# Rescheduling of the per-row-group epilogue, the late-mix jobs and the weight-matmul lag in the hand-synchronised two-layer GNN kernel

A Trainium2 kernel in raw Bass, reviewed for correctness before it was run.

## The reference

~~~python
import numpy as np
import jax
import jax.numpy as jnp
def _softmax(x, axis=-1):
    return jax.nn.softmax(x, axis=axis)
def _gelu(x):
    return jax.nn.gelu(x, approximate=True)
def _silu(x):
    return jax.nn.silu(x)
def _sigmoid(x):
    return jax.nn.sigmoid(x)
def _layernorm(x, axis=-1, eps=1e-05):
    m = jnp.mean(x, axis=axis, keepdims=True)
    v = jnp.var(x, axis=axis, keepdims=True)
    return (x - m) / jnp.sqrt(v + eps)
def _scatter_add(tgt, idx, src, axis=0):
    return tgt.at[idx].add(src)
def _segment_sum(src, seg, n):
    return jax.ops.segment_sum(src, seg, n)
kernel_name = 'mk_adj_preln_d2_adj_r2_e70964'
def setup_inputs(seed: int=0):
    np.random.seed(seed)
    _w = jnp.asarray
    def _rec_inputs():
        import jax
        import jax.numpy as jnp
        _gk = jax.random.key(seed)
        x = -0.0005207 + 1.001 * jax.random.normal(jax.random.fold_in(_gk, 1), (4096, 128), jnp.float32)
        _a = jax.random.bernoulli(jax.random.fold_in(_gk, 2), 0.00195312, (4096, 4096))
        _a = jnp.logical_or(_a, jnp.swapaxes(_a, -1, -2))
        _a = jnp.logical_or(_a, jnp.eye(4096, dtype=bool))
        _af = _a.astype(jnp.float32)
        _af = _af * jax.random.uniform(jax.random.fold_in(_gk, 3), (4096, 4096), jnp.float32, 0.05, 2.05)
        adj = _af
        return (x, adj)
    x, adj = _rec_inputs()
    def _L0_gnn_setup():
        import jax, jax.numpy as jnp
        import numpy as np
        N = 4096
        D = 128
        CUTOFF = 1.0
        MU = 1.0
        SIGMA = 0.5
        def sensitivity(r, mu, sigma):
            return jnp.exp(-(1.0 / r - 1.0 / mu) ** 2 / (2.0 * sigma * sigma))
        key = jax.random.key(seed)
        k_z, k_d, k_w = jax.random.split(key, 3)
        z = jax.random.normal(k_z, (N, D), dtype=jnp.float32)
        dist_matrix = jax.random.uniform(k_d, (N, N), dtype=jnp.float32) * 2.0 + 0.05
        W = jax.random.normal(k_w, (D, D), dtype=jnp.float32)
        B = jnp.zeros((D,), dtype=jnp.float32)
        return {'z': z, 'dist_matrix': dist_matrix, 'W': W, 'B': B}
    _L0_gnn_all = _L0_gnn_setup()
    _L0_gnn_in = {k: v for k, v in _L0_gnn_all.items() if k in ('W', 'B')}
    del _L0_gnn_all
    def _L1_gnn_setup():
        import jax, jax.numpy as jnp
        import numpy as np
        N = 4096
        D_IN = 128
        D_OUT = 128
        key = jax.random.key(seed)
        k1, k2, k3 = jax.random.split(key, 3)
        x = jax.random.normal(k1, (N, D_IN), dtype=jnp.float32)
        adj = jax.random.uniform(k2, (N, N), dtype=jnp.float32)
        W = jax.random.normal(k3, (D_OUT, D_IN), dtype=jnp.float32) * (1.0 / np.sqrt(D_IN))
        return {'x': x, 'adj': adj, 'W': W}
    _L1_gnn_all = _L1_gnn_setup()
    _L1_gnn_in = {k: v for k, v in _L1_gnn_all.items() if k in ('W',)}
    del _L1_gnn_all
    return {'x': x, 'adj': adj, 'L0_gnn_W': _L0_gnn_in['W'], 'L0_gnn_B': _L0_gnn_in['B'], 'L1_gnn_W': _L1_gnn_in['W']}
def reference(x, adj, L0_gnn_W, L0_gnn_B, L1_gnn_W):
    import jax
    import jax.numpy as jnp
    def _L0_gnn_ref(z, dist_matrix, W, B):
        import jax, jax.numpy as jnp
        import numpy as np
        N = 4096
        D = 128
        CUTOFF = 1.0
        MU = 1.0
        SIGMA = 0.5
        def sensitivity(r, mu, sigma):
            return jnp.exp(-(1.0 / r - 1.0 / mu) ** 2 / (2.0 * sigma * sigma))
        msg = z @ W + B
        sens = sensitivity(dist_matrix, MU, SIGMA)
        weights = jnp.where(dist_matrix < CUTOFF, sens, 0.0)
        return weights @ msg
    def _L1_gnn_ref(x, adj, W):
        import jax, jax.numpy as jnp
        import numpy as np
        N = 4096
        D_IN = 128
        D_OUT = 128
        A_hat = adj + jnp.eye(adj.shape[0], dtype=adj.dtype)
        d_inv_sqrt = jnp.sum(A_hat, axis=1) ** (-0.5)
        A_norm = d_inv_sqrt[:, None] * A_hat * d_inv_sqrt[None, :]
        support = x @ W.T
        out = A_norm @ support
        return jax.nn.relu(out)
    h = jnp.maximum(_layernorm(x, axis=-1), 0.0)
    x = x + _L0_gnn_ref(h, adj, L0_gnn_W, L0_gnn_B)
    h = jnp.maximum(_layernorm(x, axis=-1), 0.0)
    x = x + _L1_gnn_ref(h, adj, L1_gnn_W)
    return x
_drawn_inputs = setup_inputs
def setup_inputs(seed=0):
    import zlib
    import numpy as np
    out = dict(_drawn_inputs(seed))
    spreads = {'L0_gnn_B': (0.0, 0.435)}
    factors = {}
    for name, (base, spread) in spreads.items():
        noise = np.random.default_rng([zlib.crc32(name.encode()), seed]).standard_normal(out[name].shape)
        drawn = base * np.exp(spread * noise) if base else spread * noise
        out[name] = jnp.asarray(drawn.astype(out[name].dtype))
    for name, factor in factors.items():
        out[name] = (out[name] * factor).astype(out[name].dtype)
    return out
~~~

## The kernel before

This version passed the check below.

~~~python
from contextlib import ExitStack
import concourse.bass as bass
from concourse import mybir
P = 128
F32 = mybir.dt.float32
ALU = mybir.AluOpType
ACT = mybir.ActivationFunctionType
AX_X = mybir.AxisListType.X
EPS = 1e-5
CUTOFF = 1.0
LN_GUARD = 2.0 ** -30
G = 8
C4 = 4
Q = 4
B = 32
T = 4
RAW, KEPT, WTS, LATE = 3, 4, 5, 3
LAG = 3
PAIRS = G * C4
UNITS = 2 * PAIRS
ORDER = [[0, 1, 2, 3, 4, 5, 6, 7]]
for turn_row in range(1, G):
    young = turn_row - 1
    ORDER.append([c for c in range(G) if c // 2 != young // 2] + [young ^ 1, young])
def col(u):
    return ORDER[u // G][u % G]
def at_once(u):
    return col(u) < u // G
def spills(u):
    return col(u) >= u // G and (u // G, col(u)) != (G - 1, G - 1)
def spill_count(u):
    return sum(spills(v) for v in range(u % KEPT, u + 1, KEPT))
def once_count(u):
    return sum(at_once(v) for v in range(u + 1))
JOBS = {17: [(0, 0)], 25: [(0, 1)], 28: [(1, 1)],
        33: [(0, 2)], 35: [(1, 2)], 38: [(2, 2)],
        41: [(0, 3)], 43: [(1, 3)], 45: [(2, 3)], 47: [(3, 3)],
        48: [(0, 4)], 49: [(1, 4)], 51: [(2, 4)], 53: [(3, 4)], 55: [(4, 4)],
        56: [(1, 5)], 57: [(2, 5)], 59: [(3, 5)], 61: [(4, 5)], 63: [(5, 5)]}
TAIL = [(2, 6), (3, 6), (4, 6), (5, 6), (6, 6), (0, 5), (0, 6), (1, 6),
        (2, 7), (3, 7), (4, 7), (5, 7), (6, 7), (7, 7), (0, 7), (1, 7)]
IN_TURN = [job for u in sorted(JOBS) for job in JOBS[u]]
LOADED = IN_TURN + [job for job in TAIL if job != (G - 1, G - 1)]
ENDS = [r for r, c in TAIL if c == G - 1]
PE_SUMS = 3
def squared_by_dve(u):
    return u < PE_SUMS * G and u % 2 == 1
def dve_squares(u):
    return sum(squared_by_dve(v) for v in range(u + 1))
def act_squares(u):
    return sum(not squared_by_dve(v) for v in range(u + 1))
def first_job(u):
    return sum(len(JOBS[v]) for v in JOBS if v < u)
def late_slot(j):
    if j < len(IN_TURN):
        return j % LATE
    tail = [(len(IN_TURN) + i) % LATE for i in range(LATE)] + [LATE + i for i in range(2 * RAW)]
    return tail[(j - len(IN_TURN)) % len(tail)]
def slot_before(j):
    return max((i for i in range(j) if late_slot(i) == late_slot(j)), default=None)
def slot_count(j):
    return sum(late_slot(i) == late_slot(j) for i in range(j + 1))
def build(nc, x, adj, w0, b0, w1, out):
    N, D = x.shape
    NT = N // P
    ROWS = N // G
    W = N // (C4 * Q)
    ctx = ExitStack()
    with ctx:
        def sb(name, shape):
            return ctx.enter_context(nc.sbuf_tensor(name, shape, F32))
        def ps(name, shape):
            return ctx.enter_context(nc.psum_tensor(name, shape, F32))
        def sem(name):
            return ctx.enter_context(nc.semaphore(name))
        spill = nc.dram_tensor("adj_t_spill", [G, G, P, T * ROWS], F32, kind="Internal").ap()
        ident = sb("ident", [P, P])
        thirty_second = sb("thirty_second", [P, 1])
        quad_sum = sb("quad_sum", [P, Q, B])
        own_quad = sb("own_quad", [P, T, Q, C4])
        ones = sb("ones", [P, B])
        w0_sb = sb("w0_sb", [D, D])
        w1t = sb("w1t", [D, D])
        b_all = sb("b_all", [P, D])
        x1 = sb("x1", [P, NT, D])
        msg = sb("msg", [P, NT, D])
        support = sb("support", [P, NT, D])
        mixed = sb("mixed", [D, 2, ROWS])
        raw = sb("raw", [P, RAW, 16, W])
        kept = sb("kept", [P, KEPT, T, ROWS])
        late = sb("late", [P, LATE, T, ROWS])
        wt = sb("wt", [P, WTS, T, ROWS])
        x1t = sb("x1t", [D, ROWS])
        hid = sb("hid", [P, T, D])
        hid_t = sb("hid_t", [D, ROWS])
        bn = sb("bn", [P, 8, 6])
        mv = sb("mv", [P, NT, 2])
        var0 = sb("var0", [P, NT])
        rs0 = sb("rs0", [P, NT])
        tmp0 = sb("tmp0", [P, 8])
        bn1 = sb("bn1", [P, T, 6])
        mv1 = sb("mv1", [P, T, 2])
        rowpart = sb("rowpart", [P, 2, T, Q, C4])
        rowown = sb("rowown", [P, T, Q, C4])
        pows = sb("pows", [P, 2, T])
        inv = sb("inv", [P, 2, T])
        tmp1 = sb("tmp1", [P, 2, T])
        scale = sb("scale", [P, T])
        dinv = sb("dinv", [P, NT])
        ones_row = late[0:1, 0, 0, 0:P]
        b_row = late[0:1, 0, 0, P:P + D]
        w1_sb = late[:, 0, 1, 0:D]
        END_SLOT = (UNITS - 4) % KEPT
        mix_end = [kept[:, END_SLOT, i, :] for i in range(2)]
        fin = [kept[:, END_SLOT, 2 + i, :].rearrange("p (a d) -> p a d", a=T) for i in range(2)]
        acc0 = ps("acc0", [D, ROWS])
        side = ps("side", [P, ROWS])
        mix = [ps(f"mix{i}", [D, ROWS]) for i in range(6)]
        once_bank = mix + mix[0:2]
        tail_bank = [acc0, side] + mix[2:] + mix[0:2]
        turn_bank = [mix[2], mix[3]]
        msg_bank = [mix[4], mix[5]]
        sum_bank = [mix[0], mix[3], mix[4]]
        x_loaded = [sem(f"x_loaded{i}") for i in range(C4)]
        w_loaded = sem("w_loaded")
        raw_loaded = [sem(f"raw_loaded{i}") for i in range(RAW)]
        spilled = [sem(f"spilled{i}") for i in range(KEPT)]
        late_loaded = [sem(f"late_loaded{i}") for i in range(LATE + 2 * RAW)]
        out_written = [sem(f"out_written{i}") for i in range(2)]
        ident_zeroed = sem("ident_zeroed")
        ident_done = sem("ident_done")
        ones_done = sem("ones_done")
        quads_done = sem("quads_done")
        small_mm = sem("small_mm")
        small_copied = sem("small_copied")
        bn_done = sem("bn_done")
        mv_done = sem("mv_done")
        var_done = sem("var_done")
        rs_ln = sem("rs_ln")
        rs_exp = sem("rs_exp")
        rs_newton = sem("rs_newton")
        h0_done = sem("h0_done")
        h0_turned = sem("h0_turned")
        h0_t_done = sem("h0_t_done")
        m_multiplied = sem("m_multiplied")
        msg_done = sem("msg_done")
        turned = sem("turned")
        summed = sem("summed")
        cut_done = sem("cut_done")
        ln_done = sem("ln_done")
        inv_done = sem("inv_done")
        square_done = sem("square_done")
        quad_done = sem("quad_done")
        tiles_summed = sem("tiles_summed")
        sums_copied = sem("sums_copied")
        wt_done = sem("wt_done")
        acc0_done = sem("acc0_done")
        once_done = sem("once_done")
        late_done = sem("late_done")
        evicted = sem("evicted")
        quads_summed = sem("quads_summed")
        rows_owned = sem("rows_owned")
        rows_summed = sem("rows_summed")
        x1t_copied = sem("x1t_copied")
        x1_turned = sem("x1_turned")
        x1_done = sem("x1_done")
        stats_done = sem("stats_done")
        moments_done = sem("moments_done")
        hid_done = sem("hid_done")
        pows_done = sem("pows_done")
        pows_ln = sem("pows_ln")
        pows_exp = sem("pows_exp")
        newton = sem("newton")
        scale_done = sem("scale_done")
        hid_turned = sem("hid_turned")
        hid_t_done = sem("hid_t_done")
        sup_multiplied = sem("sup_multiplied")
        sup_done = sem("sup_done")
        mix_copied = sem("mix_copied")
        mix_added = sem("mix_added")
        mix_turned = sem("mix_turned")
        out_summed = sem("out_summed")
        out_relu = sem("out_relu")
        out_done = sem("out_done")
        adj_parts = adj.rearrange("(R e h i) (C q w) -> R h C q i e w", e=16, h=2, i=B, C=C4, q=Q)
        x_parts = x.rearrange("(C q k h i) d -> C h q i k d", C=C4, q=Q, k=T, h=2, i=B)
        out_parts = out.rearrange("(C q k h i) d -> C h q i k d", C=C4, q=Q, k=T, h=2, i=B)
        def late_tile(slot):
            if slot < LATE:
                return late[:, slot]
            half = (slot - LATE) % 2
            return raw[:, (slot - LATE) // 2, half * 8:half * 8 + 8].rearrange("p e w -> p (e w)").rearrange(
                "p (k i) -> p k i", k=T)
        def by_tile(t):
            return t.rearrange("d (q k i) -> d k q i", q=Q, k=T)
        def in_tiles(t):
            return t.rearrange("d (k q i) -> d k q i", k=T, q=Q)
        block = ctx.enter_context(nc.Block())
        @block.sync
        def _(sp):
            def load(n):
                g = n // C4
                if n >= RAW:
                    if n - RAW >= PE_SUMS * C4:
                        sp.wait_ge(summed, n - RAW + 1 - PE_SUMS * C4)
                    sp.wait_ge(turned, 2 * (n - RAW + 1))
                for e in range(0, 16, 4):
                    for q in (0, 2, 1, 3):
                        sp.dma_start(raw[q * B:(q + 1) * B, n % RAW, e:e + 4],
                                     adj_parts[g // 2, g % 2, col(2 * n) // 2, q, :, e:e + 4]
                                     ).then_inc(raw_loaded[n % RAW], 16)
            def load_x(c):
                for h in range(2):
                    for q in range(Q):
                        sp.dma_start(x1[q * B:(q + 1) * B, c * 8 + h * T:c * 8 + h * T + T],
                                     x_parts[c, h, q]).then_inc(x_loaded[c], 16)
            def store(u):
                sp.dma_start(spill[u // G, col(u)],
                             kept[:, u % KEPT].rearrange("p k i -> p (k i)")).then_inc(spilled[u % KEPT], 16)
            sp.dma_start(w0_sb[:], w0).then_inc(w_loaded, 16)
            sp.dma_start(w1_sb, w1).then_inc(w_loaded, 16)
            sp.dma_start(b_row, b0.rearrange("(a d) -> a d", a=1)).then_inc(w_loaded, 16)
            load_x(0)
            load(0)
            load_x(1)
            load(1)
            load_x(2)
            load_x(3)
            load(2)
            for u in range(UNITS):
                if spills(u):
                    sp.wait_ge(turned, u + 1)
                    store(u)
                if u % 2 == 1 and u // 2 + RAW < PAIRS:
                    load(u // 2 + RAW)
            for i, r in enumerate(ENDS):
                sp.wait_ge(out_done, i + 1)
                for q in range(Q):
                    sp.dma_start(out_parts[r // 2, r % 2, q],
                                 fin[i % 2][q * B:(q + 1) * B]).then_inc(out_written[i % 2], 16)
            for i in range(2):
                sp.wait_ge(out_written[i], 64 * (G // 2))
        @block.gpsimd
        def _(pool):
            nc.gpsimd.memset(ident[:], 0.0).then_inc(ident_zeroed, 1)
            nc.gpsimd.memset(ones_row, 1.0)
            nc.gpsimd.memset(ones[:], 1.0)
            nc.gpsimd.memset(thirty_second[:], 1.0 / B).then_inc(ones_done, 1)
            pool.wait_ge(ident_zeroed, 1)
            nc.gpsimd.affine_select(out=ident[:], in_=ident[:], compare_op=ALU.not_equal, fill=1.0, base=0,
                                    pattern=[[-1, P]], channel_multiplier=1).then_inc(ident_done, 1)
            for c in range(1, C4):
                pool.wait_ge(mv_done, c + 1)
                for a in range(c * 8, c * 8 + 8):
                    last = nc.gpsimd.tensor_scalar(support[:, a, :], x1[:, a, :], mv[:, a, 0:1], 0.0,
                                                   ALU.subtract, ALU.max)
                last.then_inc(h0_done, 1)
            for j, (r, c) in enumerate(LOADED):
                slot = late_slot(j)
                u = r * G + ORDER[r].index(c)
                before = slot_before(j)
                if before is not None:
                    pool.wait_ge(late_done, before + 1)
                elif slot >= LATE:
                    last_pair = max(n for n in range(PAIRS) if n % RAW == (slot - LATE) // 2)
                    pool.wait_ge(summed, last_pair + 1 - PE_SUMS * C4)
                    pool.wait_ge(turned, 2 * last_pair + 2)
                pool.wait_ge(spilled[u % KEPT], 16 * spill_count(u))
                pool.dma_start(late_tile(slot).rearrange("p k i -> p (k i)"),
                               spill[r, c]).then_inc(late_loaded[slot], 16)
        @block.tensor
        def _(pe):
            def turn_h0(c):
                pe.wait_ge(h0_done, c + 1)
                if c >= 1:
                    pe.wait_ge(h0_t_done, c)
                for a in range(8):
                    last = nc.tensor.transpose(turn_bank[a // 4][:, (a % 4) * P:(a % 4 + 1) * P],
                                               support[:, c * 8 + a, :], ident[:])
                last.then_inc(h0_turned, 1)
            def multiply_msg(c):
                pe.wait_ge(h0_t_done, c + 1)
                if c >= 1:
                    pe.wait_ge(msg_done, c)
                for a in range(8):
                    src = (hid_t, x1t)[a // 4]
                    last = nc.tensor.matmul(msg_bank[a // 4][:, (a % 4) * P:(a % 4 + 1) * P],
                                            src[:, (a % 4) * P:(a % 4 + 1) * P], w0_sb[:], start=True, stop=True)
                last.then_inc(m_multiplied, 1)
            def multiply_weights(u):
                first, last = u % G == 0, u % G == G - 1
                pe.wait_ge(wt_done, u + 1)
                if u < G and u % 2 == 0:
                    pe.wait_ge(msg_done, u // 2 + 1)
                if first and u >= G:
                    pe.wait_ge(x1t_copied, u // G)
                for k in range(T):
                    mm = nc.tensor.matmul(acc0[:], msg[:, col(u) * T + k, :], wt[:, u % WTS, k, :],
                                          start=(first and k == 0), stop=(last and k == T - 1))
                mm.then_inc(acc0_done, 1)
            def mix_once(u):
                g, c = u // G, col(u)
                pe.wait_ge(turned, u + 1)
                if c == g - 1:
                    pe.wait_ge(sup_done, g)
                first = [v for v in range(g * G, g * G + G) if at_once(v)][0] == u
                if first and g >= 6:
                    pe.wait_ge(evicted, g - 5)
                for k in range(T):
                    mm = nc.tensor.matmul(once_bank[g][:], support[:, c * T + k, :], kept[:, u % KEPT, k, :],
                                          start=(first and k == 0), stop=False)
                mm.then_inc(once_done, 1)
            def mix_late(j, bank, start, stop):
                r, c = LOADED[j]
                slot = late_slot(j)
                pe.wait_ge(late_loaded[slot], 16 * slot_count(j))
                for k in range(T):
                    mm = nc.tensor.matmul(bank[:], support[:, c * T + k, :], late_tile(slot)[:, k, :],
                                          start=(start and k == 0), stop=(stop and k == T - 1))
                mm.then_inc(late_done, 1)
            def sum_tiles(u):
                pe.wait_ge(turned, u + 1)
                bank = sum_bank[u // G]
                for k in range(T):
                    mm = nc.tensor.matmul(bank[k * B:(k + 1) * B, :], ones[:], kept[:, u % KEPT, k, :],
                                          start=(u % G == 0), stop=(u % G == G - 1))
                mm.then_inc(tiles_summed, 1)
            def turn_sums(g):
                pe.wait_ge(sums_copied, g + 1)
                for a in range(T):
                    mm = nc.tensor.matmul(side[:, a:a + 1], hid_t[:, a * P:(a + 1) * P], thirty_second[:],
                                          start=True, stop=True)
                mm.then_inc(quads_summed, 1)
            def sum_quads(g):
                pe.wait_ge(summed, C4 * (g + 1 - PE_SUMS))
                if g == PE_SUMS:
                    pe.wait_ge(quads_done, 2)
                nc.tensor.matmul(side[:, 0:T * Q * C4], quad_sum[:].rearrange("p q i -> p (q i)"),
                                 rowpart[:, g % 2].rearrange("p a q c -> p (a q c)"),
                                 start=True, stop=True).then_inc(quads_summed, 1)
            def turn_x1(g):
                pe.wait_ge(x1t_copied, g + 1)
                pe.wait_ge(rows_owned, g + 1)
                for a in range(T):
                    last = nc.tensor.transpose(side[:, a * P:(a + 1) * P], x1t[:, a * P:(a + 1) * P], ident[:])
                last.then_inc(x1_turned, 1)
            def turn_hid(g):
                pe.wait_ge(hid_done, g + 1)
                for a in range(T):
                    last = nc.tensor.transpose(side[:, a * P:(a + 1) * P], hid[:, a, :], ident[:])
                last.then_inc(hid_turned, 1)
            def multiply_support(g):
                pe.wait_ge(hid_t_done, g + 1)
                for a in range(T):
                    mm = nc.tensor.matmul(side[:, a * P:(a + 1) * P], hid_t[:, a * P:(a + 1) * P], w1t[:],
                                          start=True, stop=True)
                mm.then_inc(sup_multiplied, 1)
            pe.wait_ge(ident_done, 1)
            pe.wait_ge(ones_done, 1)
            pe.wait_ge(w_loaded, 48)
            nc.tensor.matmul(side[:, 0:D], ones_row, b_row, start=True, stop=True)
            nc.tensor.transpose(side[:, D:2 * D], w1_sb, ident[:]).then_inc(small_mm, 1)
            pe.wait_ge(small_copied, 1)
            for u in range(UNITS):
                g, idx = u // G, u % G
                if g == 0 and idx % 2 == 0:
                    turn_h0(idx // 2)
                    multiply_msg(idx // 2)
                if 1 <= g <= PE_SUMS and idx == 2:
                    turn_sums(g - 1)
                if g > PE_SUMS and idx == 1:
                    sum_quads(g - 1)
                if g < PE_SUMS:
                    sum_tiles(u)
                if at_once(u) and idx < G - 1 and not (g >= 6 and idx == 0):
                    mix_once(u)
                if g >= 1 and idx == 3:
                    turn_x1(g - 1)
                if g >= 1 and idx == 5:
                    turn_hid(g - 1)
                if u >= LAG:
                    multiply_weights(u - LAG)
                if g >= 1 and idx == 6:
                    multiply_support(g - 1)
                for i, (r, c) in enumerate(JOBS.get(u, [])):
                    mix_late(first_job(u) + i, mix[r], r == 0 and c == 0, (r, c) in ((0, 4), (1, 5)))
                if g >= 6 and idx == 0:
                    mix_once(u)
                if g >= 1 and idx == G - 1:
                    mix_once(u)
            def turn_out(i):
                r = ENDS[i]
                if r >= 2:
                    pe.wait_ge(mix_copied, i + 1)
                else:
                    pe.wait_ge(mix_added, i - 5)
                for a in range(T):
                    last = nc.tensor.transpose(tail_bank[r][:, a * P:(a + 1) * P], mix_end[i % 2][:, a * P:(a + 1) * P],
                                               ident[:])
                last.then_inc(mix_turned, 1)
            ended = 0
            loads = len(IN_TURN)
            for t, (r, c) in enumerate(TAIL):
                if t == 0:
                    sum_quads(G - 1)
                if t < LAG:
                    multiply_weights(UNITS - LAG + t)
                if t == 4:
                    turn_x1(G - 1)
                if t == 5:
                    turn_hid(G - 1)
                if t == 6:
                    multiply_support(G - 1)
                if (r, c) == (1, 6):
                    pe.wait_ge(sup_done, G)
                if c == G - 1 and r == 2:
                    pe.wait_ge(sup_done, G)
                if (r, c) == (G - 1, G - 1):
                    for k in range(T):
                        mm = nc.tensor.matmul(tail_bank[r][:], support[:, c * T + k, :],
                                              kept[:, (UNITS - 2) % KEPT, k, :], start=False, stop=(k == T - 1))
                    mm.then_inc(late_done, 1)
                else:
                    mix_late(loads, tail_bank[r], (r, c) in ((0, 5), (1, 6)), c == G - 1)
                    loads += 1
                if c == G - 1:
                    ended += 1
                    if ended >= 2:
                        turn_out(ended - 2)
            turn_out(G - 1)
        @block.scalar
        def _(act):
            def log(u):
                v = wt[:, u % WTS]
                act.wait_ge(cut_done, u + 1)
                nc.scalar.activation(v, v, ACT.Ln, bias=LN_GUARD).then_inc(ln_done, 1)
            def invert(u):
                v = wt[:, u % WTS]
                act.wait_ge(ln_done, u + 1)
                nc.scalar.activation(v, v, ACT.Exp, scale=-1.0).then_inc(inv_done, 1)
            def square(u):
                v = wt[:, u % WTS]
                act.wait_ge(inv_done, u + 1)
                nc.scalar.activation(v, v, ACT.Square, bias=-1.0).then_inc(square_done, 1)
            def weigh(u):
                v = wt[:, u % WTS]
                if squared_by_dve(u):
                    act.wait_ge(quad_done, dve_squares(u))
                    nc.scalar.activation(v, v, ACT.Exp, scale=-2.0, bias=-2.0).then_inc(wt_done, 1)
                else:
                    act.wait_ge(square_done, act_squares(u))
                    nc.scalar.activation(v, v, ACT.Exp, scale=-2.0).then_inc(wt_done, 1)
            def copy_sums(g):
                act.wait_ge(tiles_summed, G * (g + 1))
                if g == 0:
                    act.wait_ge(m_multiplied, C4)
                else:
                    act.wait_ge(sup_multiplied, g)
                nc.scalar.copy(in_tiles(hid_t[:]), by_tile(sum_bank[g][:])).then_inc(sums_copied, 1)
            def std_rows(c):
                v = slice(c * 8, c * 8 + 8)
                act.wait_ge(var_done, c + 1)
                nc.scalar.activation(rs0[:, v], var0[:, v], ACT.Ln).then_inc(rs_ln, 1)
                act.wait_ge(rs_ln, c + 1)
                nc.scalar.activation(rs0[:, v], rs0[:, v], ACT.Exp, scale=-0.5).then_inc(rs_exp, 1)
            def copy_h0(c):
                act.wait_ge(h0_turned, c + 1)
                if c >= 1:
                    act.wait_ge(m_multiplied, c)
                nc.scalar.copy(hid_t[:], turn_bank[0][:])
                nc.scalar.copy(x1t[:], turn_bank[1][:]).then_inc(h0_t_done, 1)
            def copy_x1t(g):
                act.wait_ge(acc0_done, (g + 1) * G)
                nc.scalar.copy(in_tiles(x1t[:]), by_tile(acc0[:])).then_inc(x1t_copied, 1)
            def log_pows(g):
                act.wait_ge(pows_done, g + 1)
                nc.scalar.activation(inv[:], pows[:], ACT.Ln).then_inc(pows_ln, 1)
            def exp_pows(g):
                act.wait_ge(pows_ln, g + 1)
                nc.scalar.activation(inv[:], inv[:], ACT.Exp, scale=-0.5).then_inc(pows_exp, 1)
            def copy_hid(g):
                act.wait_ge(hid_turned, g + 1)
                nc.scalar.copy(hid_t[:], side[:]).then_inc(hid_t_done, 1)
            def evict(r):
                act.wait_ge(late_done, IN_TURN.index((r, r + 4)) + 1)
                nc.scalar.copy(mixed[:, r], mix[r][:]).then_inc(evicted, 1)
            nc.scalar.preload_act_table_set("natural_log_exp_and_others")
            act.wait_ge(small_mm, 1)
            nc.scalar.copy(w1t[:], side[:, D:2 * D])
            nc.scalar.copy(b_all[:], side[:, 0:D]).then_inc(small_copied, 1)
            std_rows(0)
            copy_h0(0)
            for u in range(UNITS):
                g, idx = u // G, u % G
                log(u)
                if u >= 1 and not squared_by_dve(u - 1):
                    square(u - 1)
                if g >= 1 and idx == 4:
                    log_pows(g - 1)
                invert(u)
                if g >= 1 and idx == 2:
                    copy_x1t(g - 1)
                if u >= 1:
                    weigh(u - 1)
                if g == 0 and idx in (1, 3, 5):
                    std_rows((idx + 1) // 2)
                    copy_h0((idx + 1) // 2)
                if 1 <= g <= PE_SUMS and idx == 1:
                    copy_sums(g - 1)
                if g >= 6 and idx == 0:
                    evict(g - 6)
                if g >= 1 and idx == 4:
                    exp_pows(g - 1)
                    copy_hid(g - 1)
            square(UNITS - 1)
            weigh(UNITS - 1)
            copy_x1t(G - 1)
            log_pows(G - 1)
            copy_hid(G - 1)
            exp_pows(G - 1)
            for i, r in enumerate(ENDS):
                if r >= 2:
                    if i == 0:
                        act.wait_ge(once_done, once_count(UNITS - 1))
                    act.wait_ge(late_done, len(IN_TURN) + TAIL.index((r, G - 1)) + 1)
                    if i >= 2:
                        act.wait_ge(mix_turned, i - 1)
                    nc.scalar.copy(in_tiles(mix_end[i % 2]), by_tile(tail_bank[r][:])).then_inc(mix_copied, 1)
        @block.vector
        def _(dve):
            def turn(u):
                n, h = u // 2, col(u) % 2
                if u % 2 == 0:
                    dve.wait_ge(raw_loaded[n % RAW], 256 * (n // RAW + 1))
                if u >= KEPT:
                    v = u - KEPT
                    if spills(v):
                        dve.wait_ge(spilled[v % KEPT], 16 * spill_count(v))
                    if at_once(v):
                        dve.wait_ge(once_done, once_count(v))
                dst = kept[:, u % KEPT].rearrange("p k (e i) -> p e k i", i=B)
                src = raw[:, n % RAW].rearrange("p e (k h i) -> p e k h i", k=T, h=2)[:, :, :, h, :]
                nc.vector.transpose(dst, src).then_inc(turned, 1)
            def row_sum(n):
                g, jp = n // C4, n % C4
                if g >= PE_SUMS + 2 and jp == 0:
                    dve.wait_ge(quads_summed, g - 1)
                dst = rowpart[:, g % 2, :, :, jp].rearrange("p a q -> p q a")
                src = raw[:, n % RAW].rearrange("p (q a) w -> p q a w", q=Q)
                nc.vector.tensor_reduce(dst, src, AX_X, ALU.add).then_inc(summed, 1)
            def cut(u):
                v = kept[:, u % KEPT]
                dve.wait_ge(turned, u + 1)
                if u >= WTS:
                    dve.wait_ge(acc0_done, u - WTS + 1)
                nc.vector.scalar_tensor_tensor(out=wt[:, u % WTS], in0=v, scalar=CUTOFF, in1=v, op0=ALU.is_lt,
                                               op1=ALU.mult).then_inc(cut_done, 1)
            def quad(u):
                v = wt[:, u % WTS]
                dve.wait_ge(inv_done, u + 1)
                nc.vector.scalar_tensor_tensor(out=v, in0=v, scalar=-2.0, in1=v, op0=ALU.add,
                                               op1=ALU.mult).then_inc(quad_done, 1)
            def newton_step(y, a, tmp, done, before):
                nc.vector.tensor_tensor(tmp, y, y, ALU.mult).then_inc(done, 1)
                dve.wait_ge(done, before + 1)
                nc.vector.scalar_tensor_tensor(out=tmp, in0=tmp, scalar=-0.5, in1=a, op0=ALU.mult,
                                               op1=ALU.mult).then_inc(done, 1)
                dve.wait_ge(done, before + 2)
                nc.vector.scalar_tensor_tensor(out=y, in0=tmp, scalar=1.5, in1=y, op0=ALU.add,
                                               op1=ALU.mult).then_inc(done, 1)
            def take_moments(c):
                dve.wait_ge(x_loaded[c], 128)
                for a in range(8):
                    last = nc.vector.bn_stats(bn[:, a, :], x1[:, c * 8 + a, :])
                last.then_inc(bn_done, 1)
                dve.wait_ge(bn_done, c + 1)
                for a in range(8):
                    last = nc.vector.bn_aggr(mv[:, c * 8 + a, :], bn[:, a, :])
                last.then_inc(mv_done, 1)
                dve.wait_ge(mv_done, c + 1)
                nc.vector.tensor_scalar(var0[:, c * 8:c * 8 + 8], mv[:, c * 8:c * 8 + 8, 1], EPS, None,
                                        ALU.add).then_inc(var_done, 1)
                if c == 0:
                    for a in range(8):
                        last = nc.vector.tensor_scalar(support[:, a, :], x1[:, a, :], mv[:, a, 0:1], 0.0,
                                                       ALU.subtract, ALU.max)
                    last.then_inc(h0_done, 1)
            def invert_std(c):
                dve.wait_ge(rs_exp, c + 1)
                newton_step(rs0[:, c * 8:c * 8 + 8], var0[:, c * 8:c * 8 + 8], tmp0[:], rs_newton, 3 * c)
            def make_msg(c):
                dve.wait_ge(m_multiplied, c + 1)
                dve.wait_ge(rs_newton, 3 * c + 3)
                if c == 0:
                    dve.wait_ge(small_copied, 1)
                for a in range(8):
                    n = c * 8 + a
                    last = nc.vector.scalar_tensor_tensor(out=msg[:, n, :],
                                                          in0=msg_bank[a // 4][:, (a % 4) * P:(a % 4 + 1) * P],
                                                          scalar=rs0[:, n:n + 1], in1=b_all[:], op0=ALU.mult,
                                                          op1=ALU.add)
                last.then_inc(msg_done, 1)
            def make_quads():
                dve.wait_ge(ident_done, 1)
                quads = ident[:].rearrange("p (q i) -> p q i", q=Q)
                for q in range(Q):
                    nc.vector.tensor_reduce(quad_sum[:, q], ident[:].rearrange("p (q i) -> p i q", q=Q), AX_X, ALU.add)
                for a in range(T):
                    for c in range(C4):
                        last = nc.vector.tensor_reduce(own_quad[:, a, :, c:c + 1], quads, AX_X, ALU.add)
                last.then_inc(quads_done, 2)
            def own_rows(g):
                dve.wait_ge(quads_summed, g + 1)
                if g >= 1:
                    dve.wait_ge(newton, 3 * g)
                if g < PE_SUMS:
                    nc.vector.tensor_copy(pows[:, 0, :], side[:, 0:T]).then_inc(rows_owned, 1)
                    dve.wait_ge(rows_owned, g + 1)
                    return
                if g == PE_SUMS:
                    dve.wait_ge(quads_done, 2)
                nc.vector.tensor_tensor(rowown[:], side[:, 0:T * Q * C4].rearrange("p (a q c) -> p a q c", a=T, q=Q),
                                        own_quad[:], ALU.mult).then_inc(rows_owned, 1)
                dve.wait_ge(rows_owned, g + 1)
                nc.vector.tensor_reduce(pows[:, 0, :], rowown[:].rearrange("p a q c -> p a (q c)"), AX_X,
                                        ALU.add).then_inc(rows_summed, 1)
            def make_x1(g):
                rows = x1[:, g * T:(g + 1) * T, :]
                dve.wait_ge(x1_turned, g + 1)
                nc.vector.tensor_tensor(rows, side[:].rearrange("p (a d) -> p a d", a=T), rows,
                                        ALU.add).then_inc(x1_done, 1)
                dve.wait_ge(x1_done, g + 1)
                for a in range(T):
                    last = nc.vector.bn_stats(bn1[:, a, :], x1[:, g * T + a, :])
                last.then_inc(stats_done, 1)
                dve.wait_ge(stats_done, g + 1)
                for a in range(T):
                    last = nc.vector.bn_aggr(mv1[:, a, :], bn1[:, a, :])
                last.then_inc(moments_done, 1)
                dve.wait_ge(moments_done, g + 1)
                for a in range(T):
                    last = nc.vector.tensor_scalar(hid[:, a, :], x1[:, g * T + a, :], mv1[:, a, 0:1], 0.0,
                                                   ALU.subtract, ALU.max)
                last.then_inc(hid_done, 1)
                if g >= PE_SUMS:
                    dve.wait_ge(rows_summed, g + 1 - PE_SUMS)
                nc.vector.tensor_scalar(pows[:, 0, :], pows[:, 0, :], 1.0, None, ALU.add)
                nc.vector.tensor_scalar(pows[:, 1, :], mv1[:, :, 1], EPS, None, ALU.add).then_inc(pows_done, 1)
            def make_support(g):
                dve.wait_ge(pows_exp, g + 1)
                newton_step(inv[:], pows[:], tmp1[:], newton, g * 3)
                dve.wait_ge(newton, g * 3 + 3)
                nc.vector.tensor_copy(dinv[:, g * T:(g + 1) * T], inv[:, 0, :])
                nc.vector.tensor_tensor(scale[:], inv[:, 0, :], inv[:, 1, :], ALU.mult).then_inc(scale_done, 1)
                dve.wait_ge(scale_done, g + 1)
                dve.wait_ge(sup_multiplied, g + 1)
                for a in range(T):
                    last = nc.vector.tensor_scalar(support[:, g * T + a, :], side[:, a * P:(a + 1) * P],
                                                   scale[:, a:a + 1], None, ALU.mult)
                last.then_inc(sup_done, 1)
            take_moments(0)
            for u in range(UNITS):
                g, idx = u // G, u % G
                turn(u)
                if g < PE_SUMS:
                    cut(u)
                    if u >= 1 and squared_by_dve(u - 1):
                        quad(u - 1)
                elif u >= 1 and squared_by_dve(u - 1):
                    quad(u - 1)
                if idx % 2 == 1 and g >= PE_SUMS:
                    row_sum(u // 2)
                if g == 0 and idx % 2 == 0:
                    invert_std(idx // 2)
                    if idx < 6:
                        take_moments(idx // 2 + 1)
                    if idx == 2:
                        make_quads()
                elif g == 0:
                    make_msg(idx // 2)
                if g >= 1 and idx == 3:
                    own_rows(g - 1)
                if g >= PE_SUMS:
                    cut(u)
                if g >= 1 and idx == 4:
                    make_x1(g - 1)
                if g >= 1 and idx == 7:
                    make_support(g - 1)
            own_rows(G - 1)
            make_x1(G - 1)
            make_support(G - 1)
            def finish(i):
                r = ENDS[i]
                rows = slice(r * T, r * T + T)
                dve.wait_ge(mix_turned, i + 1)
                if i >= 2:
                    dve.wait_ge(out_written[i % 2], 64 * (i // 2))
                nc.vector.tensor_tensor(fin[i % 2], tail_bank[r][:].rearrange("p (a d) -> p a d", a=T),
                                        support[:, rows, :], ALU.add).then_inc(out_summed, 1)
                dve.wait_ge(out_summed, i + 1)
                for a in range(T):
                    last = nc.vector.tensor_scalar(fin[i % 2][:, a, :], fin[i % 2][:, a, :],
                                                   dinv[:, r * T + a:r * T + a + 1], 0.0, ALU.mult, ALU.max)
                last.then_inc(out_relu, 1)
                dve.wait_ge(out_relu, i + 1)
                nc.vector.tensor_tensor(fin[i % 2], fin[i % 2], x1[:, rows, :], ALU.add).then_inc(out_done, 1)
            def add_mixed(i):
                r = ENDS[i]
                dve.wait_ge(late_done, len(IN_TURN) + TAIL.index((r, G - 1)) + 1)
                dve.wait_ge(mix_turned, i - 1)
                dve.wait_ge(evicted, 2)
                nc.vector.tensor_tensor(in_tiles(mix_end[i % 2]), by_tile(tail_bank[r][:]), by_tile(mixed[:, r]),
                                        ALU.add).then_inc(mix_added, 1)
            for i, r in enumerate(ENDS):
                if r < 2:
                    add_mixed(i)
                if i >= 1:
                    finish(i - 1)
            finish(G - 1)
_INS = ["x", "adj", "L0_gnn_W", "L0_gnn_B", "L1_gnn_W"]
def kernel(**inputs):
    import numpy as _np
    import concourse.bacc as _bacc
    from concourse import mybir as _mybir
    from concourse.bass_utils import run_bass_kernel_spmd as _run
    nc = _bacc.Bacc("TRN2", target_bir_lowering=False, num_devices=1)
    arrays, args = {}, []
    for name in _INS:
        a = _np.ascontiguousarray(inputs[name])
        arrays[f"in_{name}_dram"] = a
        args.append(nc.dram_tensor(f"in_{name}_dram", a.shape, _mybir.dt.from_np(a.dtype), kind="ExternalInput").ap())
    shape = inputs["x"].shape
    args.append(nc.dram_tensor("out_0_dram", shape, _mybir.dt.float32, kind="ExternalOutput").ap())
    build(nc, *args)
    r = _run(nc, [arrays], core_ids=[0])
    return r.results[0]["out_0_dram"]
~~~

## The change

The change shortens the critical path between row groups. Weight matmuls trail the transposes by two units instead of three. The chain row sums, x1, layernorm, support runs one or two units earlier in groups before `EARLY_TURNS`, through a `STEPS` table. Late-mix jobs move forward behind a new `sup_done` wait, some squares move from VectorE to ScalarE in the first row, and `make_quads` runs before the main loop.

~~~diff
--- before.py
+++ after.py
@@ -14,9 +14,9 @@
 Q = 4
 B = 32
 T = 4
 RAW, KEPT, WTS, LATE = 3, 4, 5, 3
-LAG = 3
+LAG = 2
 PAIRS = G * C4
 UNITS = 2 * PAIRS
 ORDER = [[0, 1, 2, 3, 4, 5, 6, 7]]
 for turn_row in range(1, G):
@@ -31,21 +31,26 @@
 def spill_count(u):
     return sum(spills(v) for v in range(u % KEPT, u + 1, KEPT))
 def once_count(u):
     return sum(at_once(v) for v in range(u + 1))
-JOBS = {17: [(0, 0)], 25: [(0, 1)], 28: [(1, 1)],
-        33: [(0, 2)], 35: [(1, 2)], 38: [(2, 2)],
-        41: [(0, 3)], 43: [(1, 3)], 45: [(2, 3)], 47: [(3, 3)],
-        48: [(0, 4)], 49: [(1, 4)], 51: [(2, 4)], 53: [(3, 4)], 55: [(4, 4)],
-        56: [(1, 5)], 57: [(2, 5)], 59: [(3, 5)], 61: [(4, 5)], 63: [(5, 5)]}
+JOBS = {15: [(0, 0)], 22: [(0, 1)], 23: [(1, 1)],
+        30: [(0, 2)], 31: [(1, 2)], 33: [(2, 2)],
+        38: [(0, 3)], 39: [(1, 3)], 41: [(2, 3)], 43: [(3, 3)],
+        46: [(0, 4)], 47: [(1, 4)], 49: [(2, 4)], 51: [(3, 4)], 53: [(4, 4)],
+        55: [(1, 5)], 57: [(2, 5)], 59: [(3, 5)], 61: [(4, 5)], 63: [(5, 5)]}
 TAIL = [(2, 6), (3, 6), (4, 6), (5, 6), (6, 6), (0, 5), (0, 6), (1, 6),
         (2, 7), (3, 7), (4, 7), (5, 7), (6, 7), (7, 7), (0, 7), (1, 7)]
 IN_TURN = [job for u in sorted(JOBS) for job in JOBS[u]]
 LOADED = IN_TURN + [job for job in TAIL if job != (G - 1, G - 1)]
 ENDS = [r for r, c in TAIL if c == G - 1]
 PE_SUMS = 3
 def squared_by_dve(u):
-    return u < PE_SUMS * G and u % 2 == 1
+    return u < PE_SUMS * G and u % (4 if u < G else 2) == (3 if u < G else 1)
+EARLY_TURNS = 5
+STEPS = {"own_rows": (2, 3), "copy_x1t": (1, 2), "turn_x1": (2, 3), "make_x1": (3, 4), "copy_hid": (3, 4),
+         "turn_hid": (4, 5), "multiply_support": (5, 6), "make_support": (5, 7), "sum_quads": (1, 1)}
+def step_at(g, idx, name):
+    return g >= 1 and idx == STEPS[name][g >= EARLY_TURNS]
 def dve_squares(u):
     return sum(squared_by_dve(v) for v in range(u + 1))
 def act_squares(u):
     return sum(not squared_by_dve(v) for v in range(u + 1))
@@ -313,8 +318,9 @@
             def mix_late(j, bank, start, stop):
                 r, c = LOADED[j]
                 slot = late_slot(j)
                 pe.wait_ge(late_loaded[slot], 16 * slot_count(j))
+                pe.wait_ge(sup_done, c + 1)
                 for k in range(T):
                     mm = nc.tensor.matmul(bank[:], support[:, c * T + k, :], late_tile(slot)[:, k, :],
                                           start=(start and k == 0), stop=(stop and k == T - 1))
                 mm.then_inc(late_done, 1)
@@ -365,24 +371,24 @@
                 g, idx = u // G, u % G
                 if g == 0 and idx % 2 == 0:
                     turn_h0(idx // 2)
                     multiply_msg(idx // 2)
-                if 1 <= g <= PE_SUMS and idx == 2:
-                    turn_sums(g - 1)
-                if g > PE_SUMS and idx == 1:
+                if g > PE_SUMS and step_at(g, idx, "sum_quads"):
                     sum_quads(g - 1)
+                if step_at(g, idx, "turn_hid"):
+                    turn_hid(g - 1)
+                if step_at(g, idx, "multiply_support"):
+                    multiply_support(g - 1)
                 if g < PE_SUMS:
                     sum_tiles(u)
                 if at_once(u) and idx < G - 1 and not (g >= 6 and idx == 0):
                     mix_once(u)
-                if g >= 1 and idx == 3:
+                if 1 <= g <= PE_SUMS and step_at(g, idx, "sum_quads"):
+                    turn_sums(g - 1)
+                if step_at(g, idx, "turn_x1"):
                     turn_x1(g - 1)
-                if g >= 1 and idx == 5:
-                    turn_hid(g - 1)
                 if u >= LAG:
                     multiply_weights(u - LAG)
-                if g >= 1 and idx == 6:
-                    multiply_support(g - 1)
                 for i, (r, c) in enumerate(JOBS.get(u, [])):
                     mix_late(first_job(u) + i, mix[r], r == 0 and c == 0, (r, c) in ((0, 4), (1, 5)))
                 if g >= 6 and idx == 0:
                     mix_once(u)
@@ -404,17 +410,15 @@
                 if t == 0:
                     sum_quads(G - 1)
                 if t < LAG:
                     multiply_weights(UNITS - LAG + t)
-                if t == 4:
+                if t == 3:
                     turn_x1(G - 1)
                 if t == 5:
                     turn_hid(G - 1)
                 if t == 6:
                     multiply_support(G - 1)
                 if (r, c) == (1, 6):
-                    pe.wait_ge(sup_done, G)
-                if c == G - 1 and r == 2:
                     pe.wait_ge(sup_done, G)
                 if (r, c) == (G - 1, G - 1):
                     for k in range(T):
                         mm = nc.tensor.matmul(tail_bank[r][:], support[:, c * T + k, :],
@@ -494,25 +498,24 @@
                 g, idx = u // G, u % G
                 log(u)
                 if u >= 1 and not squared_by_dve(u - 1):
                     square(u - 1)
-                if g >= 1 and idx == 4:
-                    log_pows(g - 1)
                 invert(u)
-                if g >= 1 and idx == 2:
+                if step_at(g, idx, "copy_x1t"):
                     copy_x1t(g - 1)
                 if u >= 1:
                     weigh(u - 1)
                 if g == 0 and idx in (1, 3, 5):
                     std_rows((idx + 1) // 2)
                     copy_h0((idx + 1) // 2)
-                if 1 <= g <= PE_SUMS and idx == 1:
+                if 1 <= g <= PE_SUMS and idx == 0:
                     copy_sums(g - 1)
                 if g >= 6 and idx == 0:
                     evict(g - 6)
-                if g >= 1 and idx == 4:
+                if step_at(g, idx, "copy_hid"):
+                    log_pows(g - 1)
+                    copy_hid(g - 1)
                     exp_pows(g - 1)
-                    copy_hid(g - 1)
             square(UNITS - 1)
             weigh(UNITS - 1)
             copy_x1t(G - 1)
             log_pows(G - 1)
@@ -658,8 +661,9 @@
                     last = nc.vector.tensor_scalar(support[:, g * T + a, :], side[:, a * P:(a + 1) * P],
                                                    scale[:, a:a + 1], None, ALU.mult)
                 last.then_inc(sup_done, 1)
             take_moments(0)
+            make_quads()
             for u in range(UNITS):
                 g, idx = u // G, u % G
                 turn(u)
                 if g < PE_SUMS:
@@ -673,19 +677,17 @@
                 if g == 0 and idx % 2 == 0:
                     invert_std(idx // 2)
                     if idx < 6:
                         take_moments(idx // 2 + 1)
-                    if idx == 2:
-                        make_quads()
                 elif g == 0:
                     make_msg(idx // 2)
-                if g >= 1 and idx == 3:
-                    own_rows(g - 1)
                 if g >= PE_SUMS:
                     cut(u)
-                if g >= 1 and idx == 4:
+                if step_at(g, idx, "own_rows"):
+                    own_rows(g - 1)
+                if step_at(g, idx, "make_x1"):
                     make_x1(g - 1)
-                if g >= 1 and idx == 7:
+                if step_at(g, idx, "make_support"):
                     make_support(g - 1)
             own_rows(G - 1)
             make_x1(G - 1)
             make_support(G - 1)
~~~

## The check

The check is the build for the chip, then a run in the instruction-level simulator with its race detector on. The run must end, and the outputs must be finite and agree with the reference within bounds. The ways it can end:

A. it passes
B. a data race: two accesses to the same memory (SBUF, PSUM or DRAM) that nothing orders, a PSUM bank conflict among them
C. a semaphore race: a wait that different increments can meet, or an increment or clear that is not ordered with a wait and can change what the wait sees
D. deadlock or hang: instructions wait on each other for ever, whether the build finds the cycle, the simulator stops, or the run times out
E. NaN or inf turns up in an output or on the way
F. wrong values: finite, but they differ from the reference by more than the check allows
G. a read of memory that was never written or still holds another tile's data, or an access out of bounds
H. the build refuses the kernel: no space, an operand or instruction that the hardware rules do not allow, or a check of the builder such as low-precision accumulation
I. the chip stops the program with an error

## The review, before the run

"Step u" below means iteration u of an engine's main loop. In row g the epilogue works on group g-1.

**`kept` reuse with `LAG = 2` (least trusted).** For the `kept` slot, `turn(u)` waits only for `spilled` and `once_done`. Nothing names `sum_tiles(u-4)`, which reads the same slot in rows 0 to 2. The cover is indirect: `cut(u-1)` waited for `acc0_done >= u-5`, so `multiply_weights(u-6)` has finished.
- With LAG 3 that matmul ran at PE step u-3. Now it runs at step u-4, the same step as `sum_tiles(u-4)`.
- In program order `sum_tiles(u)` still precedes `multiply_weights(u - LAG)`, and the Trainium skill's PSUM page says matmuls complete in program order. The cover holds with no slack.
- For u = 4 and 5, `cut(u-1)` has no `acc0_done` wait. `make_msg(1)` at DVE step 3 needs `m_multiplied >= 2`, which comes at PE step 2, after `sum_tiles(0)` and `sum_tiles(1)`.

**`side` bank.** Each reader finishes before the next PE write:
- `turn_x1` waits `rows_owned`, and `turn_hid` waits `hid_done`, which follows the `make_x1` read.
- `multiply_support` waits `hid_t_done`.
- The next row's `turn_sums` or `sum_quads` at idx 1 follows `mix_once` at idx 7 of the previous row, which waits `sup_done`.
- In the tail, (1,6) still waits `sup_done >= 8`. The removed wait at (2,7) came later, so it was redundant.

**`acc0`.** `multiply_weights(8g)` at PE step 8g+2 waits `x1t_copied >= g`. ScalarE supplies this at idx 1, or idx 2 from row 5. That copy needs `acc0_done >= 8g`, reached at PE step 8g+1. In the tail, `turn_x1(7)` at t=3 waits `x1t_copied >= 8` before (0,5) restarts the bank at t=5.

**Late jobs.** The order of `IN_TURN` is unchanged, so slot numbers and `late_done` counts stay valid. Against `sup_done >= c+1`:
- Jobs 15, 22, 30 and 38 need `make_support` at DVE steps 13, 21, 29 and 37.
- Job 46, (0,4), needs DVE step 47, one step ahead. `make_support(4)` needs `multiply_support(4)`, which precedes the jobs in PE step 46. `cut(47)` needs `acc0_done >= 43`, reached at PE step 44. `turn(47)` needs `mix_once(43)`. This stalls without a cycle.
- Job 55 is the same shape: `cut(55)` needs `acc0_done >= 51`, reached at PE step 52.

**ScalarE waits ahead of PE.** `copy_hid` at idx 3 (4 from row 5) waits for `turn_hid` one PE step later. Of the `weigh` calls, PE before it needs none later than `weigh(8g+1)` or `weigh(8g+2)`, both issued earlier on ScalarE. `exp_pows` now follows `copy_hid`, and `make_support` still waits `pows_exp`.

**`hid_t`, `x1t`.** `copy_sums` at idx 0 waits `tiles_summed >= 8g` and the previous `sup_multiplied` (or `m_multiplied >= 4`). `copy_hid` follows the `turn_sums` read through `hid_turned`. `copy_x1t` follows the previous `turn_x1` through `acc0_done`.

**Mix banks.** (0,0) at step 15 restarts `mix[0]` after `turn_sums(0)` waited `sums_copied` at step 9. Banks `mix[3]` and `mix[4]` are copied before rows 3 and 4 open them. Jobs 46 and 55 close rows 0 and 1, and `evicted` gates the restarts at 48 and 56.

**Square split.** Both engines and both counters use `squared_by_dve`. Unit 23 still gets `quad(23)` at step 24 through the `elif`. The algebra, (v-2)v with scale and bias -2, is unchanged.

**DVE-side state.** `own_rows` waits `newton`, which follows `log_pows`' read of `pows`. `hid` is rewritten only after `sup_multiplied`. `rowpart` reuse waits `quads_summed >= g-1`. Same-engine reads after writes keep their waits; the skill's VectorE page says that the DRAIN does not make a same-engine read-after-write safe.

**`make_quads`.** It waits `ident_done`, depends on nothing later, and increments `quads_done` by 2 once.

**Other.** `wt` reuse still waits `acc0_done`. The first load into `late[0]` is still behind `small_mm` through `mv_done`. Shapes, dtypes and allocations are untouched.

A 90%, B 4%, C 1%, D 3%, E 0.3%, F 1%, G 0.4%, H 0.2%, I 0.1%.

Forecast: A

## The result

The version passed the check. It also gave the right result on a Trainium2 chip.

## An earlier try

An earlier version of this change failed with a data race:

~~~text
RaceCondition: Single-core race (core 0)
READ(support) without proper synchronization with prior op WRITE(support) which is DVE instruction #285, but this READ is only synchronized with DVE instructions through #279.
Prior Instruction I-3050 : DVE TensorScalarPtr wait:S[sup_multiplied]>=3 out=[dt.float32@support_set+1024:[[4096, 128], [1, 128]]] in=[dt.float32@side_set:[[512, 128], [1, 128]], dt.float32@scale_set:[[4, 128], [1, 1]]] op0=AluOpType.mult reverse0=False op1=AluOpType.bypass reverse1=False apply_transpose=False is_tensor_scalar_addr=False is_scalar_tensor_tensor=False is_tensor_tensor_scan=False negate_second_output=False 
Current Instruction I-1366 :  PE Matmult wait:S[late_loaded0]>=32 out=[dt.float32@mix0_set:[[512, 128], [1, 512]]] in=[dt.float32@late_set:[[6144, 128], [1, 512]], dt.float32@support_set+1024:[[4096, 128], [1, 128]]] start_tensor_calc=False stop_tensor_calc=False tile_size=(128, 128) tile_position=(0, 0) 
~~~

From that version to this one:

~~~diff
--- before.py
+++ after.py
@@ -319,6 +319,7 @@
                 r, c = LOADED[j]
                 slot = late_slot(j)
                 pe.wait_ge(late_loaded[slot], 16 * slot_count(j))
+                pe.wait_ge(sup_done, c + 1)
                 for k in range(T):
                     mm = nc.tensor.matmul(bank[:], support[:, c * T + k, :], late_tile(slot)[:, k, :],
                                           start=(start and k == 0), stop=(stop and k == T - 1))
@@ -417,8 +418,6 @@
                 if t == 6:
                     multiply_support(G - 1)
                 if (r, c) == (1, 6):
-                    pe.wait_ge(sup_done, G)
-                if c == G - 1 and r == 2:
                     pe.wait_ge(sup_done, G)
                 if (r, c) == (G - 1, G - 1):
                     for k in range(T):
~~~

## Which parts matter

Each of these was run through the same check:

- the change without its part at lines 18 to 39 (from `LAG = 3`) of the kernel before: deadlocked ("DeadlockException: Deadlock detected! / simulate(): machine quiescent with 29 timeline(s) still parked — deadlock: /   core 0 I-1088: parked on SemWait { wait: SyncWait { sync_type: semaphore, id: 157, ant_name: Some("x1t_copied"), wait_mode: sem_ge_imm, wait_value: Some(1), wait_reg: None }, receive_overhead_ns: 12 }")
- the change without its part at lines 408 to 416 (from `if t == 4:`) of the kernel before: passed the check

## Why

**Late jobs against `support`.** This place decided the earlier try. The race report names a read at `support_set+1024`, which is tile 8, so c = 2 and k = 0. It goes into `mix0` behind `late_loaded0` >= 32. That is job (0,2): index 3 in `IN_TURN`, slot 0, second load of that slot. The unordered write carries `sup_multiplied` >= 3, so it belongs to `make_support(2)`.

In the kernel before, (0,2) sat at step 33. That is after `mix_once(31)`, whose `if c == g - 1:` branch waits `sup_done` >= 3. Moving the job to step 30 put it ahead of that wait.

What remained at PE step 30 was too old. Row 3 has no `sum_tiles`, and unit 30 (column 3) is not `at_once`, so nothing there waits on `turned`. `multiply_weights(28)` proves only that DVE got as far as `cut(29)`, since `weigh(28)` follows `log(29)` on ScalarE. `make_support(2)` comes after `cut(29)` in DVE step 29, and its first write of `support` is the sixth instruction after it. This fits the report's "only synchronized with DVE instructions through #279" against #285.

The jobs moved to steps 15 and 22 did have cover. `sum_tiles(u)` there waits `turned >= u + 1`, and `turn(15)` and `turn(22)` follow `make_support` at steps 13 and 21.

The cure is `pe.wait_ge(sup_done, c + 1)` in `mix_late`. It moves with the job, so placement no longer matters for this hazard. It can stall without closing a cycle. For (0,4) at step 46, `multiply_support(4)` comes earlier in the same PE step. DVE's waits on the way to `make_support(4)` at step 47, such as `acc0_done` >= 43 from PE step 44, are for PE work that comes before the job.

**`LAG = 2` and the `STEPS` table belong together.** With the old `LAG` and `JOBS` the version deadlocked on `x1t_copied` >= 1. The order in code, for row 1:
- ScalarE step 9 runs `copy_x1t(0)`, which waits `acc0_done` >= 8, that is, for `multiply_weights(7)`.
- PE step 10 issues `turn_x1(0)`, which waits `x1t_copied` >= 1. With lag 3, `multiply_weights(7)` comes after it in the same step.

PE waits for ScalarE, and ScalarE waits for a matmul that stands later on PE. The only other wait on that value, in `multiply_weights(8)`, lies at PE step 11 and is never reached. With lag 2, `multiply_weights(7)` runs at PE step 9. It needs `weigh(7)`, which ScalarE issues at step 8, so the chain closes. The left-out part also held `JOBS`, but its first old entry is step 17, past the stall.

From row 5 the table uses idx 2 and 3, which by the same count would also suit lag 3 (not run alone).

**`kept` reuse.** No wait in `turn(u)` names `sum_tiles(u-4)`. From u = 6, `cut(u-1)` has already waited `acc0_done` >= u-5, so `multiply_weights(u-6)` is done. At lag 2 that matmul is in PE step u-4, just after `sum_tiles(u-4)`. For u = 4 and 5, `make_msg(1)` supplies the order. A lag of 1 would put the matmul one step too early for spilled units (not run).

**Tail.** Restoring `t == 4` and the wait at (2,7) still passed, so neither edit is needed for correctness. `turn_x1(G - 1)` waits `x1t_copied` >= 8 before (0,5) restarts `acc0` at t = 5 in both forms. (1,6) waits `sup_done` >= 8 before reusing `side`. The removed wait came later than that one.

**Not settled.** `EARLY_TURNS`, the new square split and the move of `make_quads` were not reverted separately. Their safety rests on the code and on the passing run.

## On a chip

The version also gave the right result on a Trainium2 chip, so the values held for that run. The `kept` cover relies on matmuls completing in program order, which the Trainium skill's PSUM page states. How often the chip was run, and how much timing margin it had, is not shown.

## The review in hindsight

The forecast was right. The deciding steps were the `acc0` count, "That copy needs `acc0_done >= 8g`, reached at PE step 8g+1", and the check of each late job against `sup_done >= c+1`. The deadlocked run and the earlier race bear on exactly these two places.

There are two real gaps. The `acc0` paragraph names `multiply_weights(8g)` as the waiter on `x1t_copied`. In rows 1 to 4 `turn_x1(g - 1)` stands ahead of it in the same PE step, and that is the wait that parked when the lag was 3. The conclusion survives because step 8g+1 precedes both.

The review also gave least trust to `kept`. Its reasoning there holds, but the failing runs shown were at `x1t_copied` and `support`. It tested the new `sup_done` wait only for deadlock and did not say which moved jobs would race without it.

## What to carry to other kernels

When a job is moved earlier on one engine, find the wait that used to stand in front of it, perhaps inside another function, give the job its own wait, and check that nothing the producer needs stands behind that wait. A neighbouring wait may cover some trips and not others, as `sum_tiles` covered rows 1 and 2 here and not row 3. When a pipeline lag and a step table change together, count the step at which the last producer runs against the first consumer's step, including the order inside one step. One step too late was a deadlock here.
